# A change to a kernel

A Trainium2 kernel in Tile. Each change is traced through the code before it is run; then its result is given, and at the end why.

## The inputs

The reference program's inputs, by name, type and shape:

~~~text
x: float32 [8, 64, 128, 128]
L0_conv_w1: float32 [32, 64, 3, 3]
L0_conv_b1: float32 [32]
L0_conv_w2: float32 [9, 32, 1, 1]
L0_conv_b2: float32 [9]
L1_conv_norm1_w: float32 [64]
L1_conv_norm1_b: float32 [64]
L1_conv_norm2_w: float32 [64]
L1_conv_norm2_b: float32 [64]
L1_conv_pe_norm_w: float32 [64]
L1_conv_pe_norm_b: float32 [64]
L1_conv_m_norm_w: float32 [2, 64]
L1_conv_in_proj_w: float32 [2, 256, 64]
L1_conv_conv_w: float32 [2, 2, 128, 4]
L1_conv_conv_b: float32 [2, 2, 128]
L1_conv_xproj_w: float32 [2, 2, 36, 128]
L1_conv_dtproj_w: float32 [2, 2, 128, 4]
L1_conv_dtproj_b: float32 [2, 2, 128]
L1_conv_A_log: float32 [2, 2, 128, 16]
L1_conv_Dp: float32 [2, 2, 128]
L1_conv_outproj_w: float32 [2, 64, 128]
L1_conv_normf_w: float32 [64]
L1_conv_resconv_w: float32 [64, 64, 3, 3]
L1_conv_resconv_b: float32 [64]
L1_conv_dw1_w: float32 [64, 64, 1, 1]
L1_conv_dw1_b: float32 [64]
L1_conv_dw2_w: float32 [64, 1, 3, 3]
L1_conv_dw2_b: float32 [64]
L1_conv_ffn_in_w: float32 [340, 64, 1, 1]
L1_conv_ffn_dw_w: float32 [340, 1, 3, 3]
L1_conv_ffn_out_w: float32 [64, 170, 1, 1]
~~~

## The kernel

This version passes the check below. Parts that the changes do not touch are left out, as marked.

~~~python
from contextlib import ExitStack
import concourse.bass as bass
import concourse.tile as tile
from concourse import mybir
from concourse.masks import make_identity
from concourse._compat import with_exitstack
F32 = mybir.dt.float32
BF16 = mybir.dt.bfloat16
AF = mybir.ActivationFunctionType
ALU = mybir.AluOpType
AX = mybir.AxisListType
PSUM = bass.MemoryType.PSUM
P = 128
C = 64
HALF = 64
W = 128
ROWS = 4
N = ROWS * W
NCH = HALF // ROWS
DI = 128
DS = 16
DTR = 4
KC = 4
DEPTH = 2
# ... lines 25 to 27 left out
T = 1024
NT = 2 * NCH * N // T
PAD = KC - 1
G = 4
U = G * G
PW = W + 2
# ... lines 34 to 42 stand in the diff
    ((2, 0), (3, 0), (0, 0), (1, 0), (0, 1), (1, 1), (2, 1), (3, 1)),
)
@with_exitstack
def kernel_body(ctx: ExitStack, tc: tile.TileContext, a: dict, out: bass.AP):
    nc = tc.nc
# ... lines 48 to 55 left out
        return wp.tile(shape, dt, tag=name, name=name)
    dramp = ctx.enter_context(tc.tile_pool(name="spill", bufs=1, space=bass.MemoryType.DRAM))
    def dram(shape, name):
        return dramp.tile(shape, F32, tag=name, name=name + "_dram")
    def image(name):
        return dram([C, PW * PW + PW], name)
    def pixels(img):
        return img[:, 0 : PW * PW].rearrange("c (r w) -> c r w", w=PW)
    def clear(img, lo=0, hi=PW + 1):
        nc.sync.dma_start(
            img.rearrange("c (r w) -> c r w", w=PW)[:, lo:hi],
            zero.rearrange("c (o w) -> c o w", o=1).to_broadcast([C, hi - lo, PW]),
        )
    rows = -(-(PW + 1) // NCH)
    x_img, xm_img, xn_img = image("x"), image("xm"), image("xn")
    dw_img = [image(f"dw{i}") for i in range(2)]
    def copy_x(b, i):
        r = W // NCH
        nc.sync.dma_start(pixels(x_img)[:, 1 + r * i : 1 + r * i + r, 1 : W + 1], x[b, :, r * i : r * i + r, :])
    zero = const([C, PW], "zero")
    nc.vector.memset(zero, 0.0)
    ident = const([P, P], "ident")
    make_identity(nc, ident)
    identb = const([P, P], "identb", BF16)
    nc.vector.tensor_copy(identb, ident)
    center = const([P, P], "center")
    nc.vector.memset(center, 0.0)
    nc.vector.memset(center[0:C, 0:C], -1.0 / C)
    nc.vector.memset(center[C:P, C:P], -1.0 / C)
    nc.vector.tensor_tensor(center, center, ident, ALU.add)
# ... lines 86 to 88 left out
    nc.vector.tensor_reduce(sel_y, ident.rearrange("k (m n) -> k m n", n=G), AX.X, ALU.add)
# ... lines 90 to 97 left out
    for h in range(2):
# ... lines 99 to 103 left out
        nc.vector.tensor_tensor(sel_k[0:54, :, h, :], k18[0], k18[1], ALU.add)
        nc.vector.tensor_tensor(sel_k[0:54, :, h, :], sel_k[0:54, :, h, :], k18[2], ALU.add)
    nc.vector.tensor_scalar(sel_k, sel_k, -1.0, None, ALU.mult)
    wts = [const([65, N], f"wt{i}", BF16) for i in range(2)]
# ... lines 108 to 113 left out
    hv = const([65, N], "hv")
    nc.vector.memset(hv[64:65, :], 1.0)
    wx = const([P, DEPTH, 2, 2, DI], "wx")
    wz = const([P, DEPTH, DI], "wz")
    wdt = const([P, DEPTH, 2, DI], "wdt")
    wbc = const([P, DEPTH, 2, 32], "wbc")
    wo = const([P, DEPTH, 2, 2, C], "wo")
    nc.gpsimd.memset(wo, 0.0)
    a_neg = const([P, DEPTH, 2, G, G], "a_neg")
    cbias = const([P, DEPTH, 2], "cbias")
    dtb = const([P, DEPTH, 2], "dtb")
    dskip = const([P, DEPTH, 2, DI], "dskip")
# ... lines 126 to 130 left out
    w_dram = [dram([P, n], f"w{i}") for i, n in enumerate((FRONT_W, MIX_W, FFN_W))]
# ... lines 132 to 140 left out
        return v[:, 0], v[:, 1], t[:, o - 2 * C : o - C], t[:, o - C : o], t[0:C, o : o + P], t[:, o + P : FFN_W]
    with tc.tile_pool(name="wspill", bufs=1) as fp, tc.tile_pool(name="wprep", bufs=2) as pp, \
            tc.tile_pool(name="wps", bufs=4, space=PSUM) as pps:
        with tc.manual_schedule():
            wt = [fp.tile([P, n], F32, tag=f"w{i}", name=f"w{i}") for i, n in enumerate((FRONT_W, MIX_W, FFN_W))]
# ... lines 146 to 153 stand in the diff
            def turned(lhsT, rhs, m, n):
                t = pps.tile([P, N], F32, tag="wps", name="turned")
                nc.tensor.matmul(t[0:m, 0:n], lhsT, rhs, start=True, stop=True)
                return t
            def to_blocks(dst, t, k, n):
                half = dst.shape[1] // 2
                nc.vector.tensor_copy(dst[0:k, 0:n], t[0:k, 0:n])
                nc.scalar.copy(dst[k : 2 * k, half : half + n], t[k : 2 * k, 0:n])
            def by_taps(rows, taps, n, k):
                m = rows.shape[1]
                t = pp.tile([P, k, m], F32, tag=f"taps{k}", name="taps")
                nc.vector.tensor_tensor(
                    t[0:n], rows.rearrange("n (o m) -> n o m", o=1).to_broadcast([n, k, m]),
                    taps.rearrange("n (k o) -> n k o", o=1).to_broadcast([n, k, m]), ALU.mult,
                )
                return t[0:n]
            logs_and_exps()
            w1n = pp.tile([32, C * 9], F32, tag="w1n", name="w1n")
            nc.sync.dma_start(w1n, a["L0_conv_w1"].rearrange("o c i j -> o (c i j)"))
            w2n = pp.tile([9, 32], F32, tag="w2n", name="w2n")
            nc.sync.dma_start(w2n, a["L0_conv_w2"].rearrange("o c i j -> o (c i j)"))
            dw1n = pp.tile([C, C], F32, tag="dw1n", name="dw1n")
            nc.sync.dma_start(dw1n, a["L1_conv_dw1_w"].rearrange("o c i j -> o (c i j)"))
            resn = pp.tile([C, C * 9], F32, tag="resn", name="resn")
            nc.sync.dma_start(resn, a["L1_conv_resconv_w"].rearrange("o c i j -> o (c i j)"))
            dw2n = pp.tile([P, 9], F32, tag="dw2n", name="dw2n")
            for h in range(2):
# ... lines 181 to 188 stand in the diff
            fd = a["L1_conv_ffn_dw_w"].rearrange("o c i j -> o (c i j)")
            parts = []
            for part in ((0, 0, 0, P), (1, 0, HID, P), (2, 0, HID + P, REST_HID), (2, C, P, REST_HID)):
                _, _, r0, n = part
                fn = pp.tile([P, C], F32, tag="fn", name="fn", bufs=4)
                nc.scalar.dma_start(fn[0:n, :], fw[r0 : r0 + n, :])
                fdn = pp.tile([P, 9], F32, tag="fdn", name="fdn", bufs=4)
                nc.scalar.dma_start(fdn[0:n, :], fd[r0 : r0 + n, :])
                parts.append((part, fn, fdn))
            def small(shape, name, src, n=2):
                t = pp.tile(shape, F32, tag=name, name=name, bufs=n)
                nc.sync.dma_start(t, src)
                return t
            nws, inxs, inzs, ons, dirs = [], [], [], [], []
            for l in range(DEPTH):
                nw = pp.tile([P, 1], F32, tag="nw", name="nw")
                for h in range(2):
                    nc.sync.dma_start(nw[h * C : (h + 1) * C, :], row(a["L1_conv_m_norm_w"][l]))
                nws.append(nw)
                inxs.append(small([DI, C], "inx", a["L1_conv_in_proj_w"][l, 0:DI, :]))
                inzs.append(small([DI, C], "inz", a["L1_conv_in_proj_w"][l, DI : 2 * DI, :]))
                ons.append(small([C, DI], "on", a["L1_conv_outproj_w"][l]))
                for d in range(2):
                    dirs.append((
                        small([DI, KC], "cw", a["L1_conv_conv_w"][l, d], 4),
                        small([DTR, DI], "xdt", a["L1_conv_xproj_w"][l, d, 0:DTR, :], 4),
                        small([2 * DS, DI], "xbc", a["L1_conv_xproj_w"][l, d, DTR : DTR + 2 * DS, :], 4),
                        small([DI, DTR], "dtn", a["L1_conv_dtproj_w"][l, d], 4),
                        small([DI, DS], "al", a["L1_conv_A_log"][l, d], 4),
                        small([DI, 1], "dp", row(a["L1_conv_Dp"][l, d]), 4),
                    ))
                    nc.sync.dma_start(cbias[:, l, d : d + 1], row(a["L1_conv_conv_b"][l, d]))
                    nc.sync.dma_start(dtb[:, l, d : d + 1], row(a["L1_conv_dtproj_b"][l, d]))
            for h in range(2):
                nc.sync.dma_start(b1[h * 32 : (h + 1) * 32, :], row(a["L0_conv_b1"]))
                nc.sync.dma_start(w2v[64:65, 9 * h : 9 * h + 9], a["L0_conv_b2"].rearrange("(o k) -> o k", o=1))
# ... lines 225 to 231 stand in the diff
            for t in wt:
                nc.gpsimd.memset(t, 0.0)
            nc.gpsimd.memset(w2a, 0.0)
            nc.gpsimd.memset(w2v[0:64, :], 0.0)
            w1t = twice(w1n, 32, C, 9)
            resv = twice(resn, C, C, 9)
            for k in range(9):
                i, j = divmod(k, 3)
                t1 = turned(w1t[:, k, :], ident[0:32, 0:32], P, 32)
                tr = turned(resv[:, k, :], ident[0:C, 0:C], P, C)
                if j < 2:
                    lo = slice(C * j, C * j + C)
                    nc.vector.tensor_copy(w1_pair[lo, i, :], t1[lo, 0:32])
                    nc.scalar.copy(wres_pair[lo, i, :], tr[lo, 0:C])
                    nc.vector.tensor_scalar(dw2_pair[lo, i, :], ident[lo, lo], dw2n[lo, k : k + 1], None, ALU.mult)
                else:
                    nc.vector.tensor_copy(w1_last[:, i, :], t1[:, 0:32])
                    nc.scalar.copy(wres_last[:, i, :], tr[:, 0:C])
                    nc.vector.tensor_scalar(dw2_last[:, i, :], both, dw2n[:, k : k + 1], None, ALU.mult)
            to_blocks(w2a, turned(twice(w2n, 9, 32)[:, 0, :], ident[0:9, 0:9], 64, 9), 32, 9)
            nc.vector.tensor_scalar(w2v[0:64, :], w2a, 0.6, None, ALU.mult)
            nc.vector.tensor_scalar(w2a, w2a, 0.4, None, ALU.mult)
            to_blocks(dw1, turned(twice(dw1n, C, C)[:, 0, :], ident[0:C, 0:C], P, C), C, C)
            nc.sync.dma_start(w_dram[0], wt[0])
            nc.scalar.copy(wout_a, turned(outn[:, 0:P], ident[0:C, 0:C], P, C)[:, 0:C])
# ... lines 257 to 269 stand in the diff
                    if j < 2:
                        lo = C * j
                        nc.vector.tensor_copy(wpair[lo : lo + C, i, g, c0 : c0 + n], t[lo : lo + C, 0:n])
                    else:
                        nc.scalar.copy(wlast[:, i, g, c0 : c0 + n], t[:, 0:n])
# ... lines 275 to 278 left out
            nc.vector.tensor_reduce(
                negmask.rearrange("p (n o) -> p n o", o=1), ident.rearrange("p (d n) -> p n d", n=G), AX.X, ALU.add
            )
            nc.vector.tensor_scalar(negmask, negmask, -1.0, None, ALU.mult)
            for g in range(G):
                nc.vector.tensor_copy(
# ... lines 285 to 314 stand in the diff
                        nc.vector.tensor_tensor(
                            m, t[:, 0:DS].rearrange("p (j n) -> p j n", n=G),
                            negmask.rearrange("p (o n) -> p o n", o=1).to_broadcast([P, G, G]), ALU.mult,
                        )
                        nc.vector.tensor_reduce(
# ... lines 320 to 331 stand in the diff
        nc.sync.dma_start(t[:, PAD + NT * T :], zero[:, 0:PAD])
    def first_row(c, h):
        return 2 * ROWS * c + ROWS * h
# ... lines 335 to 340 stand in the diff
    pw = ctx.enter_context(tc.tile_pool(name="ps_w", bufs=1, space=PSUM))
    py = ctx.enter_context(tc.tile_pool(name="ps_y", bufs=1, space=PSUM))
    pm = ctx.enter_context(tc.tile_pool(name="ps_mm", bufs=1, space=PSUM))
    pb = ctx.enter_context(tc.tile_pool(name="ps_bg", bufs=1, space=PSUM))
    pa = ctx.enter_context(tc.tile_pool(name="ps_acc", bufs=1, space=PSUM))
    turn = [0]
    def w_tile(name):
        turn[0] ^= 1
        return pw.tile([P, T], F32, tag=f"w{turn[0]}", name=name)
    def mm_tile(name):
        return pm.tile([P, N], F32, tag="mm", name=name)
    def bg_tile(name):
        return pb.tile([P, N], F32, tag="bg", name=name)
    def acc_tile(name):
        return pa.tile([P, N], F32, tag="acc", name=name)
    def y_tile(name):
        return py.tile([P, N], F32, tag="y", name=name)
    def stage(name):
        return wk.tile([P, T], F32, tag="stage", name=name, bufs=2)
    def tmp(name):
        return wk.tile([P, N], F32, tag="tmp", name=name, bufs=11)
    def window(img, name):
        return inp.tile([P, ROWS + 2, PW], F32, tag="win", name=name, bufs=4)
    def load_shifted(dst, img, c, h):
        for i in range(2):
            lo = PW * first_row(c, h) + i
            nc.sync.dma_start(
                dst[C * i : C * i + C].rearrange("p r w -> p (r w)"), img[:, lo : lo + (ROWS + 2) * PW]
            )
    def two_halves(outs, pair, last, wins, part, start=True, stop=True):
        for h, o in enumerate(outs):
            nc.tensor.matmul(
                o, pair[:, part, :], wins[h][:, part : part + ROWS, 0:W], start=start and part == 0, stop=False
            )
        for h, o in enumerate(outs):
            rows, lo = slice(C * h, C * h + C), 2 - h
            nc.tensor.matmul(
                o, last[rows, part, :], wins[h][rows, part : part + ROWS, lo : W + lo],
                start=False, stop=stop and part == 2,
            )
    def load_window(dst, img, c):
        for h in range(2):
            lo = PW * first_row(c, h)
            nc.sync.dma_start(
                dst[C * h : C * h + C].rearrange("p r w -> p (r w)"), img[:, lo : lo + (ROWS + 2) * PW]
            )
    def tap(win, k):
        i, j = divmod(k, 3)
        return win[:, i : i + ROWS, j : j + W]
    def as_rows(ap):
        return ap.rearrange("p (r w) -> p r w", w=W)
    class Norm:
        def means(self, ps, sq):
            self.mp = ps("ms")
            for w in range(ROWS):
                nc.tensor.matmul(
                    self.mp[:, 2 * w : 2 * w + 2], sq[:, W * w : W * w + W], half_mean, start=True, stop=True
                )
        def means_out(self):
            self.r = wk.tile([P, 2 * ROWS], F32, tag="r", name="r", bufs=4)
            nc.scalar.activation(self.r, self.mp[:, 0 : 2 * ROWS], AF.Ln, bias=eps)
            nc.scalar.activation(self.r, self.r, AF.Exp, scale=-0.5)
        def spread(self, ps):
            self.rb = ps("rb")
            for w in range(ROWS):
                for h in range(2):
                    nc.tensor.matmul(
                        self.rb[C * h : C * h + C, W * w : W * w + W],
                        self.r[:, 2 * w + h : 2 * w + h + 1].to_broadcast([P, C]), ident, start=True, stop=True,
# ... lines 410 to 416 left out
    def load_last_weights():
        k = 9 * P
        parts = []
        for lo, hi in ((0, k), (k, FFN_W)):
            t = inp.tile([P, 2, T], F32, tag="dup", name="bgw", bufs=2).rearrange("p g t -> p (g t)")
            nc.sync.dma_start(t[:, 0 : hi - lo], w_dram[2][:, lo:hi])
            parts.append(t)
        pair, rest = parts
        rows9 = [t[:, 0:k].rearrange("p (r g m) -> p r g m", r=3, m=P) for t in parts]
# ... lines 426 to 429 left out
    class Front:
# ... lines 431 to 481 left out
        def turned(self):
            self.wt = wts[self.c % 2]
            nc.scalar.copy(self.wt[0:54, :], self.tp.rearrange("p r w -> p (r w)"))
# ... lines 485 to 512 left out
        def centered(self, ps, src):
            self.cp = ps("cp")
# ... lines 515 to 524 left out
        def pointwise(self, ps=acc_tile):
# ... lines 526 to 531 left out
        def store_rows(self, img, t):
            for h in range(2):
                r0 = 1 + first_row(self.c, h)
# ... lines 535 to 548 left out
        def store_hn(self):
            for h in range(2):
                lo = PAD + N * (2 * self.c + h)
                nc.sync.dma_start(hn0_dram[self.p][:, lo : lo + N], self.hn[C * h : C * h + C, :])
        def plan(self, a):
            n1, n2, n3 = self.n1, self.n2, self.n3
            b = a - FRONT_STEP
# ... lines 556 to 562 left out
            at(b + 25, MID, self.sums)
# ... lines 564 to 569 left out
            at(b + 32, DECAY, self.turned)
            at(a + 6, REST, self.load_xb)
            for k in range(9):
                t = a + k
                at(t + 11, DECAY, self.weight, k)
                at(t + 12, MID, self.weighted, k)
# ... lines 576 to 578 left out
            at(a + 23, REST, self.centered, acc_tile, "x1")
            at(a + 24, DECAY, self.centered_out)
            at(a + 25, REST, lambda: n1.means(bg_tile, self.sq))
            at(a + 26, DECAY, n1.means_out)
            at(a + 27, REST, n1.spread, bg_tile)
            at(a + 29, MID, self.scaled, n1)
# ... lines 585 to 588 left out
            at(a + 31, REST, self.centered, acc_tile, "xn")
            at(a + 32, DECAY, self.centered_out)
            at(a + 33, REST, lambda: n2.means(acc_tile, self.sq))
            at(a + 34, DECAY, n2.means_out)
            at(a + 35, REST, n2.spread, acc_tile)
            at(a + 37, MID, self.scaled, n2)
            at(a + 37, DECAY, self.second_norm)
            at(a + 37, REST, self.store_h)
            late, end = (a + 46, a + 55) if self.c < NCH - 1 else (a + 37, a + 43)
            at(late, DECAY, self.third_square)
            at(late + 1, REST, lambda: n3.means(bg_tile, self.sq))
            at(late + 2, DECAY, n3.means_out)
            at(end - 2, REST, n3.spread, bg_tile)
            at(end, MID, self.third_norm)
            at(end, REST, self.store_hn)
        def plan_alone(self, a):
            n1, n2, n3 = self.n1, self.n2, self.n3
            b = a - FRONT_STEP
            self.alone = True
            one = bg_tile if self.c in (ALONE - 3, ALONE - 1) else mm_tile
# ... lines 609 to 615 left out
            at(b + 16, MID, self.sums)
# ... lines 617 to 622 left out
            at(b + 23, DECAY, self.turned)
            at(a + 6, REST, self.load_xb)
            for k in range(9):
                t = a + k + (k >= 3)
                at(t + 11, DECAY, self.weight, k)
                at(t + 12, MID, self.weighted, k)
                at(t + 13, REST, self.gather, k)
            at(a + 23, REST, self.store_x1)
            at(a + 23, REST, self.centered, one, "x1")
            at(a + 24, DECAY, self.centered_out)
            at(a + 25, REST, lambda: n1.means(one, self.sq))
            at(a + 26, DECAY, n1.means_out)
# ... lines 635 to 641 stand in the diff
            at(a + 31, REST, self.centered, bank, "xn")
            at(a + 32, DECAY, self.centered_out)
            at(a + 33, REST, lambda: n2.means(bank, self.sq))
            at(a + 34, DECAY, n2.means_out)
            at(a + 35, REST, n2.spread, bank)
            at(a + 37, MID, self.scaled, n2)
            at(a + 37, DECAY, self.second_norm)
            at(a + 37, REST, self.store_h)
            at(a + 37, DECAY, self.third_square)
            at(a + 38, REST, lambda: n3.means(bg_tile, self.sq))
            at(a + 39, DECAY, n3.means_out)
            end = a + (43 if self.c < ALONE - 1 else 49)
            at(end - 2, REST, n3.spread, bg_tile)
# ... lines 655 to 662 stand in the diff
                Front(b, c).plan(a + FRONT_STEP * (c - (0 if b else ALONE)))
            else:
                Front(b, c).plan_alone(a - FRONT_STEP + ALONE_STEP * (c + 1 - ALONE))
    class Mix(Front):
        def load_conv(self, img, name, h):
            if h == 0:
                setattr(self, name, [])
            getattr(self, name).append(window(img, name))
            load_shifted(getattr(self, name)[h], img, self.c, h)
        def conv(self, which, win, i):
            pair, last = mix_weights(Bg.weights)[which]
            if i == 0:
                self.cv = acc_tile("cv")
            outs = [self.cv[C * h : C * h + C, :] for h in range(2)]
            two_halves(outs, pair, last, getattr(self, win), i, stop=(which == 0))
        def branch_out(self):
            self.dwv = tmp("dwv")
            nc.scalar.activation(self.dwv, self.cv, AF.Identity, bias=vec["dw2_b"])
        def load_h(self):
            self.h0 = tmp("h0")
            nc.sync.dma_start(self.h0, h0_dram[self.p][self.c])
        def add_h(self):
            nc.tensor.matmul(self.cv, ident, self.h0, start=False, stop=True)
        def load_x1(self):
            self.x1 = tmp("x1")
# ... lines 688 to 697 stand in the diff
            n1 = self.n1
            for h in range(2):
                at(a - 6 + h, REST, self.load_conv, dw_img[self.p], "dww", h)
                at(a - 4 + h, REST, self.load_conv, xm_img, "xmw", h)
            at(a - 1, REST, self.load_h)
            for i in range(3):
                at(a + i, REST, self.conv, 0, "dww", i)
                at(a + 3 + i, REST, self.conv, 1, "xmw", i)
            at(a + 3, DECAY, self.branch_out)
# ... lines 707 to 715 stand in the diff
            at(a + 15, REST, n1.spread, bg_tile)
            at(a + 17, MID, self.scaled, n1)
            at(a + 17, DECAY, self.norm)
            at(a + 17, REST, self.store_rows, xn_img, "hc")
    def plan_mix(b, a, step):
        at(a - 4, REST, load_weights, 1)
        for c in range(NCH):
            Mix(b, c).plan(a + step * c - (7 if step == LAST_MIX_STEP and c == NCH - 1 else 0))
    class Ffn:
        def __init__(self, b, c):
            self.b, self.c, self.alone = b, c, b == B - 1
            self.win, self.ga = {}, {}
        def weights(self):
            return Bg.last if self.alone else ffn_weights(Bg.weights)
        def load(self, h):
            if not self.alone:
                self.win[h] = window(xn_img, "fw")
            else:
                if h == 0:
                    self.fw = wk.tile([P, 2, T], F32, tag="bu", name="fw", bufs=4)
                self.win[h] = self.fw[:, h, 0 : (ROWS + 2) * PW].rearrange("p (r w) -> p r w", w=PW)
            load_shifted(self.win[h], xn_img, self.c, h)
        def conv(self, g, part):
            wpair, wlast, _, _, _, _ = self.weights()
            if part == 0 and self.alone:
                w = w_tile("fp")
                self.p = [w[:, 0:N], w[:, N:T]]
            elif part == 0:
                self.p = [acc_tile("fp"), bg_tile("fp")]
# ... lines 745 to 754 left out
            for i in ((0,), (1,), (2,), ())[part]:
                for o, h, m in outs:
                    nc.tensor.matmul(
                        o, wpair[:, i, g, m], self.win[h][:, i : i + ROWS, 0:W], start=(i == 0), stop=False
                    )
            for i in ((), (), (0,), (1, 2))[part]:
                for o, h, m in outs:
                    rows, lo = slice(C * h, C * h + C), 2 - h
                    nc.tensor.matmul(
                        o, wlast[rows, i, g, m], self.win[h][rows, i : i + ROWS, lo : W + lo],
                        start=False, stop=(i == 2),
                    )
        def before_taps(self):
# ... lines 768 to 770 left out
            for i, bank in enumerate(self.banks):
                lo = C * (i < 2)
                for h in range(2):
                    r0 = 3 * (i % 2)
                    nc.tensor.matmul(
                        bank[C * h : C * h + C, 0 : 3 * PW], win_b[:, lo : lo + C],
                        self.win[h][0:C, r0 : r0 + 3, :], start=True, stop=True,
                    )
        def before_taps_out(self):
            self.pre = wk.tile([P, 2, T + 1], F32, tag="hs", name="f1", bufs=4)
            for i, bank in enumerate(self.banks):
                lo = 3 * PW * (i % 2)
                nc.scalar.copy(self.pre[:, i // 2, lo : lo + 3 * PW], bank[:, 0 : 3 * PW])
        def taps(self, i):
            _, _, _, _, _, wtap_b = self.weights()
            win = self.pre[:, i, 0 : (ROWS + 2) * PW].rearrange("p (r w) -> p r w", w=PW)
            o = tmp("gt" if i == 0 else "ct")
            for k in range(9):
                w = wtap_b[:, 9 * (1 - i) + k : 9 * (1 - i) + k + 1]
                if k == 0:
                    nc.vector.tensor_scalar(as_rows(o), tap(win, k), w, None, ALU.mult)
                else:
                    nc.vector.scalar_tensor_tensor(as_rows(o), tap(win, k), w, as_rows(o), ALU.mult, ALU.add)
# ... lines 794 to 797 left out
        def first_out(self, h):
            self.ga[h] = tmp("ga")
            nc.scalar.copy(self.ga[h], self.p[h])
        def gelus(self):
            if self.alone:
                nc.scalar.activation(self.gt, self.gt, AF.Gelu)
            else:
                self.gt = tmp("gt")
# ... lines 806 to 808 left out
            if not self.alone:
                logs_and_exps()
        def rest_times(self):
            nc.vector.tensor_tensor(self.gt, self.gt, self.rest[1], ALU.mult)
# ... lines 813 to 820 stand in the diff
            o = [self.op[C * h : C * h + C, :] for h in range(2)]
            for h in range(2):
                nc.tensor.matmul(o[h], wout_a, self.ga[h], start=True, stop=False)
            for h in range(2):
# ... lines 825 to 831 stand in the diff
            else:
                nc.scalar.copy(self.o, self.op)
        def store(self):
            for h in range(2):
                r0 = first_row(self.c, h)
                nc.sync.dma_start(
                    out[self.b, :, r0 : r0 + ROWS, :].rearrange("c r w -> c (r w)"), self.o[C * h : C * h + C, :]
                )
        def plan(self, a):
            early = 12 if self.alone else 0
            at(a - 4 - early, REST, self.load, 0)
            at(a - 3 - early, REST, self.load, 1)
            if self.alone:
                at(a - 6, REST, self.before_taps)
                at(a - 5, DECAY, self.before_taps_out)
                at(a - 5, REST, self.taps, 0)
                at(a - 2, REST, self.taps, 1)
                groups = ((0, 0, self.first_out, 2), (3, 1, self.times, 6))
                gelus, out = 3, 9
            else:
                groups = ((0, 0, self.first_out, 5), (6, 2, None, 0), (14, 1, self.times, 20))
                gelus, out = GELU, 20
            for t, g, end, to in groups:
                for i in range(4):
                    at(a + t + (0 if self.alone else i), REST, self.conv, g, i)
# ... lines 857 to 863 stand in the diff
            at(a + out + 2, REST, self.store)
    def plan_ffn(b, a, step):
        if step == LAST_FFN_STEP:
            at(a - 15, REST, load_last_weights)
        else:
            at(a - 4, REST, load_weights, 2)
        for c in range(NCH):
            Ffn(b, c).plan(a + step * c)
    gelu_times = {IMAGE * b + FFN_AT + FFN_STEP * c + GELU for b in range(B - 1) for c in range(NCH)}
# ... lines 873 to 877 left out
    halves = [slice(0, N), slice(N, T)]
    class Chunk:
        def __init__(self, i):
# ... lines 881 to 885 left out
            self.beside_front = (
                FRONT_AT - FRONT_STEP <= r < FRONT_AT + NCH * FRONT_STEP + 16 and not last
            ) or self.t0 < FIRST_FRONT_AT + (NCH - ALONE) * FRONT_STEP + 16
            self.prev = None
            self.bus, self.hss, self.hs, self.ws = {}, {}, {}, {}
            self.dup, self.dtp, self.bp, self.cp, self.yv = {}, {}, {}, {}, {}
            self.norm = Norm()
        def load_hn(self):
            lo = T * self.t + (PAD if self.d else 0)
            hn = hn1_dram if self.l else hn0_dram[self.b % 2]
            self.hn2 = inp.tile([P, T + 2], F32, tag="hn2", name="hn2", bufs=1)
            for i in range(2):
                nc.sync.dma_start(
                    self.hn2[C * i : C * i + C, :], hn[:, lo + i : lo + i + T + 2]
                )
        def conv(self, h):
            if h == 0:
                self.xc = inp.tile([P, T], F32, tag="xc", name="xc", bufs=3)
# ... lines 904 to 914 left out
        def gate(self, h):
            rows, off = (slice(0, C), 0) if self.d else (slice(C, P), PAD - 1)
            self.zp = getattr(self, "zp", []) + [mm_tile("zp")]
            for i, s in enumerate(halves):
                nc.tensor.matmul(
                    self.zp[h][C * i : C * i + C, :], wz[rows, self.l, C * h : C * h + C],
                    self.hn2[rows, s.start + off : s.stop + off], start=True, stop=True,
                )
        def gate_out(self, h):
            if h == 0:
                self.gt = stage("gate")
            nc.scalar.copy(self.gt[:, halves[h]], self.zp[h])
# ... lines 927 to 931 left out
        def store_gate(self):
            self.gt_d = sd.tile([DI, T], F32, tag="gate", name="gate_dram", bufs=4)
            nc.sync.dma_start(self.gt_d, self.gt)
            self.gt = {}
        def load_gate(self, h):
            self.gt[h] = tmp("gate")
# ... lines 938 to 943 left out
        def step_out(self, h):
            if h == 0:
                self.dt = stage("dt")
# ... lines 947 to 976 left out
        def load_channels(self, what, gp):
            src = {"dup": "du_d", "dtp": "dt_d"}[what]
# ... lines 979 to 985 left out
        def load_states(self, what, jp):
            lo = 2 * G * jp + (DS if what == "cp" else 0)
# ... lines 988 to 999 left out
        def over_pair(self, what, k):
            j = self.pairs[k][0]
            src = getattr(self, what)[j // 2][:, j % 2, :]
# ... lines 1003 to 1016 left out
        def scan(self, u):
# ... lines 1018 to 1024 left out
            if i == 0:
                self.hss[k] = wk.tile([P, 2, T + 1], F32, tag="hs", name="hs", bufs=4)
            w, bu, s0 = self.ws.pop(u), self.bus[k][:, i, :], self.column(u)
            to = self.hss[k][:, i, 1 - self.d : 1 - self.d + T] if self.on_pool(u) else w
            self.hs[u] = to
            if self.d == 0:
                nc.vector.tensor_tensor_scan(to, w, bu, s0, ALU.mult, ALU.add)
            else:
                nc.vector.tensor_tensor_scan(to[:, ::-1], w[:, ::-1], bu[:, ::-1], s0, ALU.mult, ALU.add)
# ... lines 1034 to 1037 left out
        def last(self, h):
            return h[:, T - 1 : T] if self.d == 0 else h[:, 0:1]
        def product(self, u):
            k, i = divmod(u, 2)
            j = self.pairs[k][0]
            out, hs, c = self.hss[k][:, i, self.d : self.d + T], self.hs[u], self.cp[j // 2][:, j % 2, :]
            if not self.on_pool(u):
                nc.vector.tensor_tensor(out, hs, c, ALU.mult)
            elif self.d == 0:
                nc.gpsimd.tensor_tensor(out, hs, c, ALU.mult)
            else:
                nc.gpsimd.tensor_tensor(out[:, ::-1], hs[:, ::-1], c[:, ::-1], ALU.mult)
        def keep(self, u):
            nc.scalar.copy(self.column(u), self.last(self.hs.pop(u)))
        def collect(self, k):
            hs, gp = self.hss.pop(k)[:, :, self.d : self.d + T], self.pairs[k][1]
            if k % 4 == 0:
                self.y = py.tile([P, N], F32, tag="y", name="y")
                for h, s in enumerate(halves):
# ... lines 1057 to 1060 left out
            for h, s in enumerate(halves):
                for i in range(2):
                    lo = C * h + 32 * i
                    nc.tensor.matmul(
                        self.y[lo : lo + 32, :], sel_y, hs[:, i, s], start=False, stop=(k % 4 == 3)
                    )
        def load_yf(self, h):
            self.yf = tmp("yf")
            nc.sync.dma_start(self.yf, yf_dram[self.t][:, halves[h]])
        def add_yf(self):
            nc.tensor.matmul(self.y, ident, self.yf, start=False, stop=False)
        def y_out(self, h):
            self.yv[h] = tmp("yv")
            if self.second:
                nc.vector.tensor_tensor(self.yv[h], self.y, self.gt[h], ALU.mult)
            else:
                nc.scalar.copy(self.yv[h], self.y)
        def store_y(self, h):
            nc.sync.dma_start(yf_dram[self.t][:, halves[h]], self.yv[h])
        def load_h(self):
            self.h = wk.tile([P, N], F32, tag="h", name="h", bufs=2)
            nc.sync.dma_start(self.h, h1_dram[self.t] if self.l else h0_dram[self.b % 2][self.t])
        def project(self):
            self.op = mm_tile("op")
            for h in range(2):
                nc.tensor.matmul(
                    self.op, wo[:, self.l, h].rearrange("p i c -> p (i c)"), self.yv[h], start=(h == 0), stop=False
                )
            nc.tensor.matmul(self.op, ident, self.h, start=False, stop=True)
        def residual(self):
            nc.scalar.copy(self.h, self.op)
        def store_h(self):
            nc.sync.dma_start(h1_dram[self.t], self.h)
        def square(self):
            self.sq = tmp("sq")
            nc.scalar.activation(self.sq, self.op, AF.Square)
        def normed(self):
            self.hn = tmp("hn")
            nc.vector.tensor_tensor(self.hn, self.h, self.norm.rb, ALU.mult)
        def weighted(self):
            nc.scalar.activation(self.hn, self.hn, AF.Copy, scale=vec["normf_w"])
        def store_hn(self):
            for i in range(2):
                src = self.hn[C * i : C * i + C, :]
                if self.l == 0:
                    lo = PAD + T * self.t + N * i
                    nc.sync.dma_start(hn1_dram[:, lo : lo + N], src)
                else:
# ... lines 1109 to 1114 stand in the diff
                    at(t, FEED, fn, *args)
                else:
                    at(t - 1, REST, fn, *args)
            at(b + (5 if self.i == NCH - 2 else 3), REST, self.load_hn)
            for h in range(2):
# ... lines 1120 to 1142 left out
            at(b - 4, REST, self.load_states, "cp", j0)
            at(b - 3, REST, self.load_channels, "dup", 1)
            at(b - 2, REST, self.load_channels, "dtp", 1)
            at(b - 1, REST, self.load_states, "cp", 1 - j0)
# ... lines 1147 to 1155 left out
            for h in range(2):
# ... lines 1157 to 1160 left out
                if self.second:
                    at(b + 8 * h + 11, MID, self.y_out, h)
# ... lines 1163 to 1178 left out
            at(b + 19, MID, self.normed)
# ... lines 1180 to 1183 left out
    for i, c in enumerate(chunks):
        c.prev = chunks[i - 1] if i else None
        c.plan()
    for t, step, img in ((FIRST_FRONT_AT - ALONE * ALONE_STEP - 20, 2, dw_img[0]), (64, 8, xm_img), (192, 8, xn_img), (320, 8, dw_img[1])):
        for i in range(NCH):
            lo, hi = rows * i, min(rows * i + rows, PW + 1)
            if lo < hi:
                at(t + step * i, REST, clear, img, lo, hi)
    for b in range(B):
        a, last = IMAGE * b, b == B - 1
        plan_front(b, a - IMAGE + FRONT_AT if b else FIRST_FRONT_AT)
        plan_mix(b, a + (LAST_MIX_AT if last else MIX_AT), LAST_MIX_STEP if last else MIX_STEP)
        plan_ffn(b, a + (LAST_FFN_AT if last else FFN_AT), LAST_FFN_STEP if last else FFN_STEP)
    with tc.manual_schedule():
        for key in sorted(steps):
            for fn, args in steps[key]:
# ... lines 1200 to 1208 left out
def kernel(**inputs):
# ... lines 1210 to 1214 left out
    arrays, args = {}, {}
    for name in _INS:
        v = _np.ascontiguousarray(inputs[name])
        arrays[f"in_{name}"] = v
        args[name] = nc.dram_tensor(f"in_{name}", v.shape, mybir.dt.from_np(v.dtype), kind="ExternalInput").ap()
# ... lines 1220 to 1224 left out
~~~

## The check

Each version is built for the chip and then run in the instruction-level simulator with its race detector on. The run must end, and the outputs must be finite and agree with the reference within bounds. A version can fail by a data race, a semaphore race, a deadlock, NaN or inf, wrong values, a read of memory that it has not written, or a refusal by the build. The simulator fills memory that was never written with NaN and refuses most reads of bytes that still belong to an earlier tile. Tile gives a tile its slot at its first write; tiles of one tag take their slots in the order in which the code first writes them, while other ready work may be reordered; a deadlock over slots is found when the kernel is built.

## Change 1, to the kernel above

~~~diff
--- before.py
+++ after.py
@@ -34,9 +34,9 @@
 FEED, SCAN, MID, PROD, EXP, DECAY, REST = range(7)
 IMAGE = 4 * NT * U
 FRONT_STEP, MIX_STEP, FFN_STEP = 24, 13, 24
-FRONT_AT, MIX_AT, FFN_AT = 593, 990, 1202
+FRONT_AT, MIX_AT, FFN_AT = 593, 990, 1204
 SILU, SOFTPLUS, GELU = 11, 18, 11
-ALONE, ALONE_STEP, FIRST_FRONT_AT = 8, 12, -3
+ALONE, ALONE_STEP, FIRST_FRONT_AT, SLOW = 3, 12, -123, 98
 LAST_MIX_STEP, LAST_MIX_AT, LAST_FFN_STEP, LAST_FFN_AT = 16, 826, 8, 1034
 PAIRS = (
     ((0, 0), (1, 0), (2, 0), (3, 0), (2, 1), (3, 1), (0, 1), (1, 1)),
@@ -146,8 +146,8 @@
             w1_pair, w1_last, dw1 = front_weights(wt[0])
             (dw2_pair, dw2_last), (wres_pair, wres_last) = mix_weights(wt[1])
             wpair, wlast, wout_a, wout_b, win_b, wtap_b = ffn_weights(wt[2])
-            def twice(src, n, m, k=1):
-                t = pp.tile([n, k, 2, m], F32, tag=f"twice{k * m}", name="twice")
+            def twice(src, n, m, k=1, name=None):
+                t = pp.tile([n, k, 2, m], F32, tag=name or f"twice{k * m}", name="twice")
                 nc.vector.tensor_copy(t[:, :, 0, :], src.rearrange("n (m k) -> n k m", k=k))
                 nc.scalar.copy(t[:, :, 1, :], src.rearrange("n (m k) -> n k m", k=k))
                 return t.rearrange("n k h m -> n k (h m)")
@@ -181,8 +181,8 @@
                 nc.sync.dma_start(
                     dw2n[h * C : (h + 1) * C, :], a["L1_conv_dw2_w"].rearrange("c o i j -> c (o i j)")
                 )
-            for i in range(0, PW + 1, rows):
-                clear(x_img, i, min(i + rows, PW + 1))
+            for i in range(3):
+                clear(x_img, rows * i, rows * i + rows)
             outn = pp.tile([C, HID], F32, tag="outn", name="outn")
             nc.scalar.dma_start(outn, a["L1_conv_ffn_out_w"].rearrange("o c i j -> o (c i j)"))
             fw = a["L1_conv_ffn_in_w"].rearrange("o c i j -> o (c i j)")
@@ -225,7 +225,7 @@
             for name in vec:
                 for h in range(2):
                     nc.sync.dma_start(vec[name][h * C : (h + 1) * C, :], row(a["L1_conv_" + name]))
-            for i in range(NCH):
+            for i in range(3):
                 copy_x(0, i)
             both = pp.tile([P, C], F32, tag="both", name="both", bufs=1)
             nc.vector.tensor_tensor(both, ident[:, 0:C], ident[:, C:P], ALU.add)
@@ -257,13 +257,17 @@
             t = turned(outn[:, P:HID], ident[0:C, 0:C], REST_HID, C)
             for h in range(2):
                 nc.scalar.copy(wout_b[C * h : C * h + REST_HID, :], t[0:REST_HID, 0:C])
-            for (g, c0, r0, n), fn, fdn in parts:
+            def tapped(part, fn, fdn):
+                n = part[3]
+                return by_taps(twice(fn[0:n, :], n, C)[:, 0, :], fdn[0:n, :], n, 9)
+            ahead = tapped(*parts[0])
+            for q, ((g, c0, r0, n), fn, fdn) in enumerate(parts):
+                fn2, ahead = ahead, tapped(*parts[q + 1]) if q + 1 < len(parts) else None
                 if g == 2:
                     nc.scalar.copy(win_b[:, c0 : c0 + n], turned(fn[0:n, :], ident[0:n, 0:n], C, n)[0:C, 0:n])
                     for h in range(2):
                         k0 = 9 * (c0 > 0)
                         nc.sync.dma_start(wtap_b[C * h : C * h + n, k0 : k0 + 9], fd[r0 : r0 + n, :])
-                fn2 = by_taps(twice(fn[0:n, :], n, C)[:, 0, :], fdn[0:n, :], n, 9)
                 for k in range(9):
                     i, j = divmod(k, 3)
                     t = turned(fn2[:, k, :], ident[0:n, 0:n], P, n)
@@ -285,30 +289,29 @@
                     sel_d[:, g, :].rearrange("k (d n) -> k d n", n=G),
                     ident[:, 32 * g : 32 * g + 32].rearrange("k (d o) -> k d o", o=1).to_broadcast([P, 32, G]),
                 )
+            for d in dirs:
+                nc.scalar.activation(d[4], d[4], AF.Exp)
+            inx2 = [twice(inxs[l], DI, C)[:, 0, :] for l in range(DEPTH)]
+            taps = by_taps(inx2[0], dirs[0][0], DI, KC)
             for l in range(DEPTH):
-                nw, inx, inz, on = nws[l], inxs[l], inzs[l], ons[l]
-                inx2 = twice(inx, DI, C)[:, 0, :]
-                t = turned(twice(inz, DI, C)[:, 0, :], ident, P, DI)
-                nc.vector.tensor_scalar(wz[:, l, :], t[:, 0:DI], nw, None, ALU.mult)
-                for g in range(2):
-                    to_blocks(
-                        wo[:, l, g].rearrange("p i c -> p (i c)"),
-                        turned(twice(on[:, C * g : C * g + C], C, C)[:, 0, :], ident[0:C, 0:C], P, C), C, C,
-                    )
+                nw, inz, on = nws[l], inzs[l], ons[l]
+                inz2 = twice(inz, DI, C, name="inz2")[:, 0, :]
+                on2 = [twice(on[:, C * g : C * g + C], C, C, name="on2")[:, 0, :] for g in range(2)]
                 for d in range(2):
                     cw, xdt, xbc, dtn, al, dp = dirs[2 * l + d]
-                    taps = by_taps(inx2, cw, DI, KC)
+                    dtt = pp.tile([DTR, DI], F32, tag="dtt", name="dtt")
+                    nc.scalar.copy(dtt, turned(dtn, ident, DTR, DI)[0:DTR, 0:DI])
+                    t = turned(xbc, ident[0:32, 0:32], DI, 32)
+                    nc.scalar.copy(wbc[:, l, d, :], t[:, 0:32])
+                    now, i = taps, 2 * l + d + 1
+                    if i < 2 * DEPTH:
+                        taps = by_taps(inx2[i // 2], dirs[i][0], DI, KC)
                     for j in range(KC):
-                        t = turned(taps[:, j, :], ident, P, DI)
+                        t = turned(now[:, j, :], ident, P, DI)
                         at = j if d == 0 else KC - 1 - j
                         lo = slice(C * (at % 2), C * (at % 2) + C)
                         nc.vector.tensor_scalar(wx[lo, l, d, at // 2, :], t[lo, 0:DI], nw[lo], None, ALU.mult)
-                    t = turned(xbc, ident[0:32, 0:32], DI, 32)
-                    nc.scalar.copy(wbc[:, l, d, :], t[:, 0:32])
-                    dtt = pp.tile([DTR, DI], F32, tag="dtt", name="dtt")
-                    nc.scalar.copy(dtt, turned(dtn, ident, DTR, DI)[0:DTR, 0:DI])
                     nc.scalar.copy(wdt[:, l, d, :], turned(xdt, dtt, DI, DI)[:, 0:DI])
-                    nc.scalar.activation(al, al, AF.Exp)
                     for g in range(G):
                         t = turned(sel_d[:, g, :], al, P, DS)
                         m = pp.tile([P, G, G], F32, tag="am", name="am")
@@ -320,12 +323,18 @@
                             a_neg[:, l, d, g, :].rearrange("p (j o) -> p j o", o=1), m, AX.X, ALU.add
                         )
                     nc.vector.tensor_scalar(dskip[:, l, d, :], ident, dp, None, ALU.mult)
+                t = turned(inz2, ident, P, DI)
+                nc.vector.tensor_scalar(wz[:, l, :], t[:, 0:DI], nw, None, ALU.mult)
+                for g in range(2):
+                    to_blocks(
+                        wo[:, l, g].rearrange("p i c -> p (i c)"), turned(on2[g], ident[0:C, 0:C], P, C), C, C,
+                    )
     x1_dram = [dram([NCH, P, N], f"x1{i}") for i in range(2)]
     h0_dram = [dram([NT, P, N], f"h0{i}") for i in range(2)]
     h1_dram = dram([NT, P, N], "h1")
     hn0_dram = [dram([C, NT * T + 2 * PAD], f"hn0{i}") for i in range(2)]
     hn1_dram = dram([C, NT * T + 2 * PAD], "hn1")
-    x2_dram = dram([NCH, P, N], "x2")
+    branch_dram = dram([NCH, P, N], "branch")
     yf_dram = dram([NT, DI, T], "yf")
     for t in (*hn0_dram, hn1_dram):
         nc.sync.dma_start(t[:, 0:PAD], zero[:, 0:PAD])
@@ -335,6 +344,7 @@
     steps = {}
     def at(time, phase, fn, *args):
         steps.setdefault((time, phase), []).append((fn, args))
+    beside = at
     inp = ctx.enter_context(tc.tile_pool(name="in", bufs=2))
     wk = ctx.enter_context(tc.tile_pool(name="wk", bufs=2))
     sd = ctx.enter_context(tc.tile_pool(name="between", bufs=3, space=bass.MemoryType.DRAM))
@@ -635,7 +645,7 @@
             at(a + 27, REST, n1.spread, one)
             at(a + 29, MID, self.scaled, n1)
             at(a + 29, DECAY, self.first_norm)
-            bank = y_tile if a + 37 < 3 else acc_tile
+            bank = y_tile if a + 37 < 3 - SLOW else acc_tile
             at(a + 30, REST, self.pointwise, bank)
             at(a + 31, DECAY, self.pointwise_out)
             at(a + 31, REST, self.store_rows, dw_img[self.p], "dwt")
@@ -655,8 +665,14 @@
             at(end, MID, self.third_norm)
             at(end, REST, self.store_hn)
     def plan_front(b, a):
-        for i in range(NCH if b else 0):
-            at(a - FRONT_STEP - 24 + i, REST, copy_x, b, i)
+        for i in range(NCH):
+            if b:
+                at(a - FRONT_STEP - 24 + i, REST, copy_x, b, i)
+            elif i > 2:
+                t = a - FRONT_STEP - 31 + ALONE_STEP * (i - ALONE)
+                if rows * i < PW + 1:
+                    at(t - 6, REST, clear, x_img, rows * i, min(rows * i + rows, PW + 1))
+                at(t, REST, copy_x, b, i)
         at(a - FRONT_STEP - 3 - (0 if b else (ALONE + 1) * ALONE_STEP), REST, load_weights, 0)
         for c in range(NCH):
             if b or c >= ALONE:
@@ -688,10 +704,12 @@
             nc.sync.dma_start(self.x1, x1_dram[self.p][self.c])
         def times(self):
             nc.vector.scalar_tensor_tensor(self.dwv, self.cv, vec["resconv_b"], self.dwv, ALU.add, ALU.mult)
-        def plus(self):
-            nc.gpsimd.tensor_tensor(self.x1, self.x1, self.dwv, ALU.add)
-        def store_x2(self):
-            nc.sync.dma_start(x2_dram[self.c], self.x1)
+        def store_branch(self):
+            nc.sync.dma_start(branch_dram[self.c], self.dwv)
+        def centered_sum(self, ps):
+            self.cp = ps("cp")
+            nc.tensor.matmul(self.cp, center, self.x1, start=True, stop=False)
+            nc.tensor.matmul(self.cp, center, self.dwv, start=False, stop=True)
         def norm(self):
             nc.scalar.activation(self.hc, self.hc, AF.Identity, bias=vec["norm2_b"], scale=vec["norm2_w"])
         def plan(self, a):
@@ -707,9 +725,8 @@
             at(a + 2, REST, self.load_x1)
             at(a + 5, REST, self.add_h)
             at(a + 8, MID, self.times)
-            at(a + 8, REST, self.plus)
-            at(a + 10, REST, self.store_x2)
-            at(a + 11, REST, self.centered, bg_tile, "x1")
+            at(a + 8, REST, self.store_branch)
+            at(a + 11, REST, self.centered_sum, bg_tile)
             at(a + 12, DECAY, self.centered_out)
             at(a + 13, REST, lambda: n1.means(bg_tile, self.sq))
             at(a + 14, DECAY, n1.means_out)
@@ -813,8 +830,12 @@
         def times(self, h):
             nc.vector.tensor_tensor(self.ga[h], self.ga[h], self.p[h], ALU.mult)
         def load_x2(self):
-            self.o = stage("o")[:, 0:N] if self.alone else tmp("o")
-            nc.sync.dma_start(self.o, x2_dram[self.c])
+            both = stage("o") if self.alone else None
+            self.o, self.o2 = (both[:, 0:N], both[:, N:T]) if self.alone else (tmp("o"), tmp("o2"))
+            nc.sync.dma_start(self.o, x1_dram[self.b % 2][self.c])
+            nc.sync.dma_start(self.o2, branch_dram[self.c])
+            if self.alone:
+                nc.gpsimd.tensor_tensor(self.o, self.o, self.o2, ALU.add)
         def project(self):
             _, _, wout_a, wout_b, _, _ = self.weights()
             self.op = y_tile("fo") if self.alone else bg_tile("fo")
@@ -825,7 +846,8 @@
                 rows = slice(C * h, C * h + REST_HID)
                 nc.tensor.matmul(o[h], wout_b[rows, :], self.gt[rows, :], start=False, stop=self.alone)
             if not self.alone:
-                nc.tensor.matmul(self.op, ident, self.o, start=False, stop=True)
+                nc.tensor.matmul(self.op, ident, self.o, start=False, stop=False)
+                nc.tensor.matmul(self.op, ident, self.o2, start=False, stop=True)
         def add(self):
             if self.alone:
                 nc.vector.tensor_tensor(self.o, self.o, self.op, ALU.add)
@@ -857,7 +879,7 @@
                 for h in range(2 if end else 0):
                     at(a + to, MID if end == self.times else DECAY, end, h)
             at(a + gelus, REST, self.gelus)
-            at(a + gelus + 2, MID, self.rest_times)
+            at(a + gelus + (2 if self.alone else 3), MID, self.rest_times)
             at(a + out - 5, REST, self.load_x2)
             at(a + out, REST, self.project)
             at(a + out + 2, DECAY, self.add)
@@ -1109,6 +1131,8 @@
                     r0 = 1 + 2 * ROWS * self.t + ROWS * i
                     nc.sync.dma_start(pixels(xm_img)[:, r0 : r0 + ROWS, 1 : W + 1], as_rows(src))
         def plan(self):
+            def at(t, phase, fn, *args):
+                beside((t if t >= SLOW else 2 * t - SLOW if t >= 0 else t - SLOW), phase, fn, *args)
             b = self.t0 - 2 * U
             def feed(t, fn, *args):
                 if self.beside_front:
~~~

### Trace

1. The hunks in order:
   - FFN_AT moves to 1204. ALONE becomes 3, FIRST_FRONT_AT becomes -123, and SLOW = 98 is new.
   - `twice` gains a tag name.
   - Three x_img clears and three copies stay in the setup; the others move to `plan_front`.
   - The FFN taps run one part ahead (tag taps9).
   - The layer weights are reordered (tags twice64, inz2, on2, taps4, dtt, PSUM wps).
   - `x2_dram` becomes `branch_dram`, and `beside = at` is added.
   - The y/acc choice now tests `3 - SLOW`.
   - Mix drops the Pool add and stores dwv; `centered_sum` uses two matmuls into bg.
   - `load_x2` reads x1 and the branch; `project` gains a matmul.
   - `rest_times` moves by one step when not alone.
   - `Chunk.plan` remaps its times.

2. Is x_img cleared before it is filled? NCH = 16, PW = 130, rows = ceil(131/16) = 9.
   - Clear i covers rows 9i..9i+8. Copy i writes rows 8i+1..8i+8.
   - Setup: clears 0..26, copies 1..24.
   - i = 3: clear 27..35, copy 25..32. i = 14: clear 126..130, copy 113..120. i = 15: 135 < 131 is false, so no clear; copy 121..128.
   - Clear i starts at 9i, beyond 8i where copy i-1 ended, and it is placed six steps before copy i. No clear erases pixels, and every border column gets its zero.

3. Does a front chunk load rows before they are copied? Chunk c reads rows 8c..8c+9 and, through the one-element shift, one element of row 8c+10. Row 8c+9 belongs to copy c+1.
   - Chunks 0 and 1 need copies 1 and 2, both in the setup.
   - Chunk 2 is planned alone at a = -123-24 = -147, b = -171. Copy 3 is at -123-24-31 = -178, which is b-7.
   - Chunk 3 has a = -123, b = -147. Copy 4 is at -166, which is b-19. Copy 15 is at -34; chunk 14 has b = 117.
   - The lines that place the x load (556-562, 609-615) are left out. `load_weights` for chunk 0 stands at -198, b-3, and `load_xb` only at a+6. No printed line puts the x load before b-7, so the printed lines do not show a failure.

4. The prep tags, two slots by default.
   - taps9: part 0 is made ahead. Trip q=0 holds parts 0 and 1. Trip q=1 makes part 2 in part 0's slot after part 0's nine matmuls. Trip q=3 makes nothing. The tuple parses as `ahead, (tapped(...) if ... else None)`.
   - twice64: the two `inx2` tiles fill both slots. The later `twice` calls carry tags inz2 and on2, so none asks for a third slot.
   - taps4: `now` and `taps` are the two live tiles. i = 1, 2, 3 select inx2[0], inx2[1], inx2[1], and i = 4 makes none.
   - on2: l=0 makes two, both read at that trip's end; l=1 then takes the same slots.
   - dtt is written before the `xdt` matmul. Exp on each `d[4]` precedes every `sel_d` matmul. Each `turned` result is consumed before four more are made.
   - The new tags add 4 slots of 512 bytes, 2 KiB per partition; the full total cannot be formed.

5. Does the time map disturb the scan's own order? t < 0 gives t-98, 0 gives -98, 97 gives 96, and 98 gives 98. The map is strictly increasing, and all chunks use it through the local `at`, which `feed` also resolves to. Phases stay. Ties and tile turns within the scan keep their order.

6. Does `load_hn` follow the front's `store_hn`? A d=0 chunk reads three columns before its tile up to its end, so it needs only front chunks up to its own.
   - Chunk 0: front a = -171, store at a+43 = -128. Load -29 maps to -127.
   - Chunk 1: store -116, load -13 → -111.
   - Chunk 2: end a+49 = -98, load 3 → -92.
   - Chunk 3: -123+55 = -68, load 19 → -60.
   - Chunk 7: 28, load 83 → 68. Chunk 8: 52, load 99.
   - Chunk 13: 172, load 179. Chunk 14: 196, load 192+5 = 197.
   - Chunk 15: 165+43 = 208, load 211.
   
   Every store comes first in program order, by one step at the tightest; Tile then orders the DRAM write and read.

7. PSUM tags with one slot: can a front tile straddle a scan tile?
   - Front 1 uses mm for centering and the means, from -136 to -130. The scan's hn load is only at -127, so its mm tiles come later.
   - `bank`: a+37 is -134, -122 and -110 for c = 0, 1, 2, all below -95, so y. The last read is at -110. Slots k of chunk 0 belong to t0 = 0, which maps to -98, and the old threshold 3 maps to -92. The y tile is free by then.
   - Fronts 0 and 2 take bg, the same parity pattern relative to ALONE as before. Regular fronts name acc and bg in the printed lines, while the scan names mm, y and w.
   - The chunk lines 1120-1178 are partly left out, so other ps choices cannot be checked.

8. dw_img[0] clears run from -179 in steps of 2 to -151. The first `store_rows` into it is at -171+31 = -140, after the last clear. The other images' clears keep their times.

9. Mix: `times` is at a+8 MID and `store_branch` at a+8 REST, so dwv is final. `centered_sum` at a+11 opens the bg tile with start=True over the whole bank and adds with start=False. The Trainium skill's page on PSUM says the first clears the bits and the next accumulates where they are set. center·x1 + center·dwv equals the old centering of the sum. No printed Mix line needs the summed x1 afterwards.

10. FFN sources.
    - branch_dram[c] is written at 990+13c+8 for a middle image and read at 1204+24c+15. The last image writes at 826+16c+8 (c = 15: 1067) and reads at 1034+8c+4 (c = 15: 1158). For c = 0 it is 834 against 1038.
    - x1_dram[0] is read for the last time at 1579. A possible front of image 2 would store x1 from 1617+23 = 1640. x1 is not overwritten early.
    - Branch data read until 1579 precedes the next mix at 1850 or later.
    - Alone: both halves of one stage tile are loaded, then Pool adds SBUF to SBUF, which is legal. Otherwise ident·o and ident·o2 close one group, with stop on the second.

11. `rest_times` at a+14 MID: could conv group 1 take the acc or bg slot first? Its conv is at a+14 REST, and MID (2) sorts before REST (6). The read still comes first. Mix 15 finishes bg at 1185+17 = 1202, before the FFN's first bg at 1204.

12. tmp has 11 slots. The FFN adds one: ga×2, gt, o, o2 make five between a+15 and a+20. The scan's visible ones are two gates, yf, two yv, sq and hn, seven if all overlapped. Within one chunk they do not: in each half yf is consumed by `add_yf` before that half's yv is made, and sq and hn follow the projection. An exact count needs left-out lines; the printed ones do not force twelve live tiles.

13. Forecast: no fault follows from the printed lines. The riskiest access is chunk 0's read of hn0_dram at -127, closed by `at(end, REST, self.store_hn)` at -128. What remains is a slot cycle over tmp or a PSUM tag, or an x load earlier than b-7, in lines left out. A pass is expected.

Verdict before the run: it passes the check (chance of passing: 75 in 100).

### Result

The version passed the check. It also gave the right result on a Trainium2 chip.

## Why change 1 passed

A near version produced NaN or inf:

~~~text
NonfiniteError: hn00_dram_776 has 65472 nan elements, 99.70760233918129%
~~~

From that version to this one (the hunks that bear on the fault; 13 others are left out):

~~~diff
--- before.py
+++ after.py
@@ -35,7 +35,7 @@
 IMAGE = 4 * NT * U
 FRONT_STEP, MIX_STEP, FFN_STEP = 24, 13, 24
-FRONT_AT, MIX_AT, FFN_AT = 593, 990, 1202
+FRONT_AT, MIX_AT, FFN_AT = 593, 990, 1204
 SILU, SOFTPLUS, GELU = 11, 18, 11
-ALONE, ALONE_STEP, FIRST_FRONT_AT, SLOW = 3, 12, -123, 102
+ALONE, ALONE_STEP, FIRST_FRONT_AT, SLOW = 3, 12, -123, 98
 LAST_MIX_STEP, LAST_MIX_AT, LAST_FFN_STEP, LAST_FFN_AT = 16, 826, 8, 1034
 PAIRS = (
~~~

The new start is tightest where scan chunk 0 reads what front chunk 0 stores. With ALONE 3 and FIRST_FRONT_AT -123, front 0 gets a = -123 - 24 + 12·(1 - 3) = -171, so `at(end, REST, self.store_hn)` stands at -128. Chunk 0 (first step 0, assumed because its line is left out) has b = -32 and asks for `load_hn` at -29. `beside((t if t >= SLOW else 2 * t - SLOW if t >= 0 else t - SLOW), ...)` with SLOW = 98 places that at -127, one step after the store.

The near version had SLOW = 102, which gives -131, three steps before the same store. Its message fits. One load covers 64·1026 = 65,664 elements. The 65,472 NaN are 64·1023, and the rest are the 64·3 pads filled by `nc.sync.dma_start(t[:, 0:PAD], zero[:, 0:PAD])`. So the load met a tensor in which only the pad was written.

The code's `for key in sorted(steps)` fixes the program order, and Tile orders a read only after a write that precedes it in that order. The stated check adds that unwritten memory is NaN. The other printed edit of the near diff, `FFN_AT`, leaves this pair of times alone; the 13 hunks left out cannot be checked here. The near version on a chip: not run.

The trace in hindsight. The forecast was right. Step 6 decided it: store -128 against load -127, with the later pairs recounted and correct (-116/-111, -98/-92, -68/-60, 28/68, 52/99, 172/179, 196/197, 208/211). Step 13 named this access and its closing line, which the near version's message confirms.

Steps 3, 7 and 12 rested partly on left-out lines: the time of the x load, the other PSUM choices, and the live count of `tmp`. Step 6 also needs chunk 0's first step, which is not printed. The pass settles these doubts for the check, as it does the space total left open in step 4. The same version also gave the right result on the chip.

To carry over. When a hand-made schedule shifts or stretches one set of steps against another, compute the sorted time of each first DRAM store and of the load that needs it. A load traced ahead of its store gets no order after it.
